# A change to a kernel

A Trainium2 kernel in Tile. Each change is traced through the code before it is run; then its result is given, and at the end why.

## The inputs

From the reference program:

~~~python
kernel_name = 'mk_seq_postln_d1_jaxref_r4_a786d5'
_drawn_inputs = setup_inputs
def setup_inputs(seed: int=0):
    np.random.seed(seed)
    _w = jnp.asarray
    def _L0_attn_setup():
        import jax, jax.numpy as jnp
        import numpy as np
        B, N, E, H = (2, 512, 256, 16)
        D = E // H
        LN_EPS = 1e-05
        key = jax.random.key(seed)
        k1, k2 = jax.random.split(key)
        x = jax.random.normal(k1, (B, N, E), dtype=jnp.float32)
        gamma = jnp.ones((E,), dtype=jnp.float32)
        beta = jnp.zeros((E,), dtype=jnp.float32)
        w_qkv = jax.random.normal(k2, (3 * E, E), dtype=jnp.float32) * E ** (-0.5)
        return {'x': x, 'gamma': gamma, 'beta': beta, 'w_qkv': w_qkv}
    _L0_attn_in = _L0_attn_setup()
    def _L0_ffn_setup():
        import jax, jax.numpy as jnp
        import numpy as np
        D_IN, D_HID = (256, 1024)
        def _ternary(key, shape):
            return jax.random.randint(key, shape, -1, 2).astype(jnp.float32)
        def _tlin(x, w, s):
            return jnp.einsum('bsi,oi->bso', x, w) * s
        key = jax.random.key(seed)
        ks = jax.random.split(key, 12)
        inv = lambda fan: 1.0 / np.sqrt(fan).astype(np.float32)
        return {'x': jax.random.normal(ks[0], (4, 512, D_IN), dtype=jnp.float32), 'w1_w': _ternary(ks[1], (D_HID, D_IN)), 'w1_s': jax.random.uniform(ks[2], (D_HID,), dtype=jnp.float32) * inv(D_IN), 'w2_w': _ternary(ks[3], (D_HID, D_IN)), 'w2_s': jax.random.uniform(ks[4], (D_HID,), dtype=jnp.float32) * inv(D_IN), 'h1_w': _ternary(ks[5], (D_HID, D_HID)), 'h1_s': jax.random.uniform(ks[6], (D_HID,), dtype=jnp.float32) * inv(D_HID), 'h2_w': _ternary(ks[7], (D_HID, D_HID)), 'h2_s': jax.random.uniform(ks[8], (D_HID,), dtype=jnp.float32) * inv(D_HID), 'w3_w': _ternary(ks[9], (D_IN, D_HID)), 'w3_s': jax.random.uniform(ks[10], (D_IN,), dtype=jnp.float32) * inv(D_HID)}
    _L0_ffn_in = _L0_ffn_setup()
    _d = {'L0_attn_x': _L0_attn_in['x'], 'L0_attn_gamma': _L0_attn_in['gamma'], 'L0_attn_beta': _L0_attn_in['beta'], 'L0_attn_w_qkv': _L0_attn_in['w_qkv'], 'L0_ffn_w1_w': _L0_ffn_in['w1_w'], 'L0_ffn_w1_s': _L0_ffn_in['w1_s'], 'L0_ffn_w2_w': _L0_ffn_in['w2_w'], 'L0_ffn_w2_s': _L0_ffn_in['w2_s'], 'L0_ffn_h1_w': _L0_ffn_in['h1_w'], 'L0_ffn_h1_s': _L0_ffn_in['h1_s'], 'L0_ffn_h2_w': _L0_ffn_in['h2_w'], 'L0_ffn_h2_s': _L0_ffn_in['h2_s'], 'L0_ffn_w3_w': _L0_ffn_in['w3_w'], 'L0_ffn_w3_s': _L0_ffn_in['w3_s']}
    _x0 = _d['L0_attn_x']
    _d['L0_attn_x'] = jax.random.normal(jax.random.fold_in(jax.random.key(seed), 1), (1, 4096, 256), dtype=_x0.dtype)
    del _x0
    return _d
def setup_inputs(seed=0):
    import zlib
    import numpy as np
    out = dict(_drawn_inputs(seed))
    spreads = {'L0_attn_gamma': (1.0, 0.2), 'L0_attn_beta': (0.0, 0.1)}
    factors = {'L0_ffn_w1_w': 8.0,
     'L0_ffn_w1_s': 8.0,
     'L0_ffn_w2_w': 8.0,
     'L0_ffn_w2_s': 8.0,
     'L0_ffn_h1_w': 8.0,
     'L0_ffn_h1_s': 8.0,
     'L0_ffn_h2_w': 8.0,
     'L0_ffn_h2_s': 8.0,
     'L0_ffn_w3_w': 8.0,
     'L0_ffn_w3_s': 8.0}
    for name, (base, spread) in spreads.items():
        noise = np.random.default_rng([zlib.crc32(name.encode()), seed]).standard_normal(out[name].shape)
        drawn = base * np.exp(spread * noise) if base else spread * noise
        out[name] = jnp.asarray(drawn.astype(out[name].dtype))
    for name, factor in factors.items():
        out[name] = (out[name] * factor).astype(out[name].dtype)
    return out
~~~

## The kernel

This version passes the check below. Parts that the changes do not touch are left out, as marked.

~~~python
from contextlib import ExitStack, contextmanager
import concourse.bass as bass
import concourse.tile as tile
from concourse import mybir
from concourse.masks import make_identity
F32 = mybir.dt.float32
FR = mybir.dt.float32r
AF = mybir.ActivationFunctionType
ALU = mybir.AluOpType
AX = mybir.AxisListType
PSUM = bass.MemoryType.PSUM
DRAM = bass.MemoryType.DRAM
N, E, H, D = 4096, 256, 16, 16
HID = 1024
HALF = 512
EPS = 1e-5
P = 128
B = 512
NB = N // B
NQ = H // 4
KR = 50
QB = 4
EXTRA = 5.0
HOLD = 6
KEEP = 3
PATIENCE = 4
BACK = 0.06
PB = 7
SLOTS = 2
ROW = 3
EARLY = 2.0
ORDER = (0, 1, 2, 3, 4, 6, 7, 5)
FIRST = 2
MM = 0.233
TRANSPOSE = 0.14
BLOCK = 84.0
NEG = -3e38
WEIGHTS = (("w1T", 2, HID), ("w2T", 2, HID), ("h1T", 8, HID), ("h2T", 8, HID), ("w3T", 8, E))
def tokens(ap):
    return ap.rearrange("(t p) e -> p t e", p=P)
class Layer:
    def __init__(self, tc, a):
        self.tc, self.nc, self.a = tc, tc.nc, a
        self.last = {}
    def pool(self, ctx, name, bufs=1, **kw):
        return ctx.enter_context(self.tc.tile_pool(name=name, bufs=bufs, reuse_waits="tile", **kw))
    def after(self, inst, name):
        self.tc.add_manual_dep(
            inst, name, mybir.DependencyInfo(mybir.DependencyClass.NoSync, mybir.DependencyReason.DATA),
            reason="in order",
        )
    @contextmanager
    def in_order(self, *engines):
        block = self.nc.cur_bb.bb
        start = len(block.instructions)
        yield
        last = {}
        for i in block.instructions[start:]:
            if i.engine in engines and "DMA" not in type(i).__name__:
                if i.engine in last:
                    self.after(i, last[i.engine])
                last[i.engine] = i.name
    def chain(self, key):
        inst = self.nc.cur_bb.bb.instructions[-1]
        if key in self.last:
            self.after(inst, self.last[key])
        self.last[key] = inst.name
    def run(self):
        tc, nc, a = self.tc, self.nc, self.a
        with ExitStack() as ctx:
            dram = self.pool(ctx, "dram", space=DRAM)
            cst = self.pool(ctx, "cst")
            self.small = self.pool(ctx, "small", 4)
            self.qaug = [dram.tile([H, 48, B], F32, name=f"qaug{b}") for b in range(NB)]
            self.kaug = [dram.tile([H, KR, B], F32, name=f"kaug{b}") for b in range(NB)]
            self.vaug = [dram.tile([NQ, P, 4, 4, D + 1], F32, name=f"vaug{b}") for b in range(NB)]
            self.attn = [dram.tile([B, E], F32, name=f"attn{b}") for b in range(NB)]
            self.ident = cst.tile([P, P], F32, name="ident")
            make_identity(nc, self.ident)
            self.mhalf = cst.tile([P, 4], F32, name="mhalf")
            nc.gpsimd.memset(self.mhalf, -0.5)
            self.wbad = cst.tile([P, 22], F32, name="wbad")
            self.wseq = (
                [("glu", g, 0) for g in range(4)]
                + [(n, g, k) for n in ("h1T", "h2T") for g in range(4) for k in range(2)]
                + [("w3T", 0, k) for k in range(2)]
            )
            self.sc = {}
            for n in ("w1_s", "w2_s", "h1_s", "h2_s"):
                self.sc[n] = cst.tile([P, 8], F32, name=n)
            self.w1_half = cst.tile([P, 8], F32, name="w1_half")
            self.w12 = cst.tile([P, 8], F32, name="w12")
            self.s3 = cst.tile([P, E], F32, name="s3")
            own = mybir.EngineType
            with ExitStack() as fctx, self.in_order(own.PE, own.DVE, own.Activation, own.Pool):
                self.layer(fctx)
            bad = self.verdict(cst)
            with tc.If(bad > 0), ExitStack() as gctx:
                self.general(gctx)
    def scales(self):
        for n, t in self.sc.items():
            self.nc.sync.dma_start(t, self.a[n].rearrange("(c p) -> p c", p=P))
        self.nc.gpsimd.tensor_scalar(self.w1_half, self.sc["w1_s"], 0.5, None, ALU.mult)
        self.nc.gpsimd.tensor_tensor(self.w12, self.w1_half, self.sc["w2_s"], ALU.mult)
        s3 = self.a["w3_s"].rearrange("(o f) -> o f", o=1)
        self.nc.sync.dma_start(self.s3, s3.broadcast_to([P, E]))
    def norm_steps(self, dst, src):
        nc, small = self.nc, self.small
        mv, rs, mr = (small.tile([P, 4, n], F32, name=name) for n, name in ((2, "mv"), (1, "rs"), (1, "mr")))
        def stats(ts):
            for t in ts:
                st = small.tile([P, 6], F32, name="st")
                nc.vector.bn_stats(st, src[:, t])
                nc.vector.bn_aggr(mv[:, t], st)
        def scale():
            ve = small.tile([P, 4], F32, name="ve")
            nc.gpsimd.tensor_scalar(ve, mv[:, :, 1], EPS, None, ALU.add)
            nc.gpsimd.tensor_tensor(rs[:, :, 0], ve, self.mhalf, ALU.pow)
        def shift():
            nc.vector.scalar_tensor_tensor(mr[:, :, 0], mv[:, :, 0], -1.0, rs[:, :, 0], ALU.mult, ALU.mult)
        def apply(ts):
            for t in ts:
                nc.scalar.activation(dst[:, t], src[:, t], AF.Identity, bias=mr[:, t], scale=rs[:, t])
        return (
            (2, lambda: stats((0, 1))), (0, lambda: stats((2, 3))), (0, scale), (2, shift),
            (0, lambda: apply((0, 1))), (0, lambda: apply((2, 3))),
        )
    def layernorm(self, dst, src):
        for _, step in self.norm_steps(dst, src):
            step()
    def defer(self, lane, fn, delay=0, patience=None):
        if self.tail:
            return fn()
        self.lanes[lane].append([delay, patience, fn])
    def chore(self, ripe):
        done = False
        names = list(self.lanes)
        turn = self.clock % len(names)
        for name in names[turn:] + names[:turn]:
            lane = self.lanes[name]
            if not lane:
                continue
            c = lane[0]
            if c[0] > 0:
                c[0] -= 1
            elif done:
                continue
            elif c[1] is None or ripe or c[1] <= 0:
                lane.pop(0)
                c[2]()
                done = True
            else:
                c[1] -= 1
    def settle(self, lane, left=0):
        if self.tail or len(self.lanes[lane]) <= left:
            return
        while len(self.lanes[lane]) > left:
            yield None, True
        until = self.clock + 2
        while self.clock < until:
            yield None, True
    def take(self, what):
        while what in self.busy and not self.tail:
            yield None, True
        self.busy.add(what)
    def free(self, what):
        self.busy.discard(what)
    def projections(self, ctx):
        nc, a, ps = self.nc, self.a, self.ps
        one = self.pool(ctx, "p1", side="right")
        wk = self.pool(ctx, "pw", 2, side="right")
        def fetch(b):
            xb = wk.tile([P, 4, E], F32, name="xb")
            nc.sync.dma_start(xb, tokens(a["x"][b * B : (b + 1) * B]))
            return xb
        def front(b, xb):
            xn = wk.tile([P, 2, B], F32, name="xn", bufs=1)
            for c in range(2):
                tp = ps.tile([P, B], F32, name="m", tag="m")
# ... lines 180 to 185 left out
            xh = wk.tile([P, 2, B], FR, name="xh")
            nc.vector.tensor_copy(xh, xn)
            xl = wk.tile([P, 2, B], FR, name="xl")
            nc.vector.tensor_tensor(xl, xn, xh.bitcast(F32), ALU.subtract)
            parts[b] = xh, xl
        w = one.tile([P, 2, 3 * E], F32, name="wqkv")
        nc.scalar.dma_start(w, a["wqkvT"].rearrange("(k p) f -> p k f", p=P))
        gam = one.tile([P, 2], F32, name="gam")
        nc.scalar.dma_start(gam, a["gamma"].rearrange("(c p) -> p c", p=P))
        bet = one.tile([P, 2], F32, name="bet")
        nc.scalar.dma_start(bet, a["beta"].rearrange("(c p) -> p c", p=P))
        parts = {}
# ... lines 198 to 202 left out
        wh = one.tile([P, 2, 3 * E], FR, name="wh")
        nc.vector.tensor_copy(wh, w)
        wl = one.tile([P, 2, 3 * E], FR, name="wl")
        nc.vector.tensor_tensor(wl, w, wh.bitcast(F32), ALU.subtract)
        ones = one.tile([32, B], F32, name="ones")
        nc.gpsimd.memset(ones, 1.0)
        vst = [one.tile([P, NQ, 4, 4, D + 1], F32, name=f"vst{i}") for i in range(2)]
# ... lines 210 to 212 left out
        for b in range(NB):
            xh, xl = parts.pop(b)
            prods = [(wh, xh, c) for c in range(2)] + [(wl, xh, c) for c in range(2)] + [(wh, xl, c) for c in range(2)]
            for off, dst, order in ((E, self.kaug, (0, 0, 1)), (0, self.qaug, (0, 1, 0))):
                kp = ps.tile([P, 2, B], F32, name="s", tag="s", bufs=3)
# ... lines 218 to 222 left out
                kh = wk.tile([P, 2, B], FR, name="kh")
                nc.scalar.copy(kh, kp)
                kl = wk.tile([P, 2, B], FR, name="kl")
# ... lines 226 to 242 left out
            vps = ps.tile([P, 4, E], F32, name="s", tag="s", bufs=3)
# ... lines 244 to 255 left out
    def layer(self, ctx):
        nc = self.nc
        actx, pctx, fctx = ExitStack(), ExitStack(), ctx
        ctx = actx
        one = self.pool(ctx, "a1")
        small = self.pool(ctx, "as", 3)
        mk = self.pool(ctx, "mk", 2)
# ... lines 263 to 266 left out
        ps = self.ps = self.pool(ctx, "aps", space=PSUM)
        self.projected = -1
        self.clock = 0
        self.hold = 0
        self.saving = 0
        self.lanes = {"next": [], **{i: [] for i in range(SLOTS)}}
        self.busy = set()
        self.live = 0
        self.next = self.spare = None
        self.tail = False
        self.ahead = 0.0
        finished = set()
        queue = list(ORDER[:-1])
        slots = [None] * SLOTS
        turn = 0
        project = self.projections(pctx)
        def piece():
            nonlocal project, turn
            if project:
                for x in project:
                    return x
                project = None
                pctx.close()
                self.feed_pools(fctx)
            for _ in range(SLOTS):
                if not slots[turn] and self.next and not self.lanes["next"]:
                    slots[turn] = self.feed(*self.next, turn)
                    self.next = None
                if slots[turn]:
                    x = next(slots[turn], None)
                    if x is None:
                        slots[turn] = None
                    elif x[0] is not None:
                        return x
                turn = (turn + 1) % SLOTS
            return None, True
        def prepare():
            if not project and not self.next and queue and queue[0] in finished and self.live < 3:
                if "at" not in self.busy:
                    b = queue.pop(0)
                    self.next = b, self.start(b)
            self.more = bool(queue or self.next)
        while self.projected < FIRST - 1:
            piece()
        half = P // 2
        pick_f = wk.tile([P, 2, P], F32, name="ao")
        nc.gpsimd.memset(pick_f, 0.0)
        tri_f = wk.tile([P, P], F32, name="ao")
# ... lines 315 to 326 left out
        pick = one.tile([P, 2, P], FR, name="pick")
        nc.vector.tensor_copy(pick, pick_f)
        tri = one.tile([P, P], FR, name="tri")
        nc.vector.tensor_copy(tri, tri_f)
        opsum = ps.tile([P, B], F32, name="opsum")
        nc.vector.memset(opsum, 0.0)
        self.scales()
        steps = [(qb, qd) for qb in ORDER for qd in range(NQ)]
# ... lines 335 to 338 left out
        loaded, tiles = {"m": 0, "s": 0}, {}
        def fetch(kind, key):
            seq = order[kind]
            j = seq.index(key)
            while loaded[kind] < min(j + 2, len(seq)) and seq[loaded[kind]][2] <= self.projected:
                qb, qd, kb = nxt = seq[loaded[kind]]
                kt = (mk if kind == "m" else sk).tile([P, 2, B], FR, name=kind + "k")
# ... lines 346 to 351 left out
                if kind == "s":
                    vt = sk.tile([P, 4, 4, D + 1], F32, name="vk")
# ... lines 354 to 360 left out
        def row_max(qb, qd):
            qt = qtile[qb, qd] = qp.tile([P, 2, B], FR, name="qt")
# ... lines 363 to 367 left out
            mp = small.tile([P, 2, 2, 4, NB], F32, name="mp")
            nc.gpsimd.memset(mp, NEG)
            for kb in range(qb + 1):
                kt, _ = fetch("m", (qb, qd, kb))
                for t in range(4):
                    k1 = (t + 1) * P if kb == qb else B
                    for r in range(2):
                        m = ps.tile([P, 2, B], F32, name="s", tag="s", bufs=3)
# ... lines 376 to 390 left out
            mx = small.tile([P, 2, 2, 4], F32, name="mx")
            nc.vector.tensor_reduce(mx.rearrange("p e r t -> p r e t"), mp, AX.X, ALU.max)
            def rows():
                tr = ps.tile([P, 2, B], F32, name="s", tag="s", bufs=3)[:, 0]
                nc.tensor.transpose(tr[:16, :P], mx.rearrange("p e r t -> p (e r t)"), self.ident)
                nm = small.tile([16, P], F32, name="nm", bufs=1)
                nc.scalar.mul(nm, tr[:16, :P], -1.0)
                hl = small.tile([16, 2, P], FR, name="hl", bufs=1)
# ... lines 399 to 408 left out
        def scores(qb, qd, kb, t):
# ... lines 410 to 413 left out
            for r in range(2):
                s = ps.tile([P, 2, B], F32, name="s", tag="s", bufs=3)
# ... lines 416 to 420 left out
                p = pp.tile([P, 2, B], F32, name="p")
# ... lines 422 to 430 left out
        def product(qb, qd, kb, t, first, last, pt):
# ... lines 432 to 440 left out
            osb = wk.tile([P, B], F32, name="osb", bufs=1)
            (nc.vector.tensor_copy if self.hold else nc.scalar.copy)(osb, opsum)
            def divide():
                tr = ps.tile([P, 2, B], F32, name="s", tag="s", bufs=3)[:, 0]
# ... lines 445 to 447 left out
                rl = small.tile([P, 4, 4], F32, name="rl")
                nc.vector.reciprocal(rl, trv[:, :, :, D])
                if qb == ORDER[-1]:
                    if qd == 0:
                        assert "at" not in self.busy
                        self.busy.add("at")
                        self.final = self.fk.tile([P, 4, E], F32, name="at")
                    ao = self.final[:, :, qd * 64 : (qd + 1) * 64].rearrange("p t (j d) -> p t j d", d=D)
                else:
                    ao = wk.tile([P, 4, 4, D], F32, name="ao")
# ... lines 458 to 466 left out
        begun, now, wa, wb = 0, 0, 0.0, 0.0
        size = [4 * qb + 2.5 for qb, _ in steps]
        left = sum(4 * (qb + 1) for qb, _ in steps)
        ends = 4 * (steps[-1][0] + 1) * NQ
        whole = left - sum(4 * (qb + 1) for qb, _ in steps[: NQ * FIRST])
        self.done = 0.0
        lead = 0.0
        pending = []
        def ahead():
            nonlocal begun, wa
            for s in steps:
                while self.projected < s[0]:
                    piece()
                for w in row_max(*s):
                    wa += w
                    yield
                begun += 1
        def behind():
            nonlocal now, wb, lead, left
            for i, (qb, qd) in enumerate(steps):
                now = i
                grow = size[i + 1] - size[i] if i + 1 < len(steps) else 0
                extra = min(EXTRA, 0.8 * size[i])
                lead = size[i] + extra
                yield False
                units = [(kb, t) for kb in [qb] + list(range(qb)) for t in range(4)]
                for n, u in enumerate(units):
                    lead = size[i] + grow * n / len(units) + extra
                    for pt in scores(qb, qd, *u):
                        wb += (4 - u[1]) / 8 if u[0] == qb else 0.5
                        self.ahead = max(0.0, self.ahead - BACK)
                        if len(pt) == 2:
                            left -= 1
                            pending.append((self.clock, qb, qd, *u, n == 0, n + 1 == len(units), pt))
                        yield True
        def products(n):
            for _ in range(n):
                _, *x = pending.pop(0)
                product(*x)
                if x[5]:
                    break
# ... lines 508 to 527 left out
        maxima, exps = ahead(), behind()
        next(exps)
        row, starting, more = 0, True, True
        while more:
            can_m = begun < min(now + QB - 1, len(steps))
            full = self.saving and len(pending) >= KEEP
            can_s = not (self.hold or full) or not can_m
            if starting:
                can_s = can_s and begun > now and not any(f.__name__ == "rows" for _, f in late)
            if can_m and (wa < wb + lead + self.ahead or not can_s):
                next(maxima, None)
                self.hold = max(0, self.hold - 1)
            elif can_s:
                if 2 * len(pending) + 2 > PB:
                    products(1)
                got = next(exps, None)
                more = got is not None
                starting = got is False
                if got is not True:
                    continue
# ... lines 548 to 552 left out
        while pending:
            products(1)
        while late:
            late.pop(0)[1]()
        early = self.spare is not None
        if early:
            self.finish()
        while queue or self.next or any(slots) or any(self.lanes.values()):
            self.clock += 1
            prepare()
            self.chore(True)
            piece()
        if self.spare is None:
            self.reserve(0)
        if not early:
            self.finish()
        actx.close()
        self.tail = True
        self.tacts = self.pool(fctx, "ta", 4)
        self.traw = self.pool(fctx, "tr", 2)
        self.tps = self.pool(fctx, "tps", 8, space=PSUM)
        for _ in self.feed(ORDER[-1], self.loaded, self.spare):
            pass
    def feed_pools(self, ctx):
        self.fw = [self.pool(ctx, f"fw{i}", 3, side="right") for i in range(SLOTS)]
        self.fa = self.pool(ctx, "fa", 4, side="right")
        self.fk = self.pool(ctx, "fk", side="right")
        self.ft = self.pool(ctx, "ft", 2, side="right")
        self.wtiles = [[], []]
    def weights(self, slot, n):
        while len(self.wtiles[slot]) < min(n, len(self.wseq)):
            wt = self.fw[slot].tile([P, 4, 256], FR, name="wt")
            for dst, src in self.sources(len(self.wtiles[slot]), wt):
                self.nc.gpsimd.dma_start(dst, src)
            self.wtiles[slot].append(wt)
        return self.wtiles[slot]
    def load(self, b):
        self.live += 1
        x1 = self.fk.tile([P, 4, E], F32, name="x1", bufs=3)
        self.nc.sync.dma_start(x1, tokens(self.a["x"][b * B : (b + 1) * B]))
        return x1
    def start(self, b):
        nc = self.nc
        self.busy.add("at")
        x1 = self.load(b)
        at = self.fk.tile([P, 4, E], F32, name="at")
        nc.sync.dma_start(at, tokens(self.attn[b]))
        def total():
            nc.gpsimd.tensor_tensor(x1, x1, at, ALU.add)
            self.free("at")
        self.defer("next", total, 7)
        for delay, step in self.norm_steps(x1, x1):
            self.defer("next", step, delay)
        return x1
    def reserve(self, slot):
        self.spare = slot
        self.loaded = self.load(ORDER[-1])
        self.weights(slot, 2)
    def finish(self):
        self.nc.vector.tensor_tensor(self.loaded, self.loaded, self.final, ALU.add)
        self.nc.sync.dma_start(tokens(self.attn[ORDER[-1]]), self.final)
        self.layernorm(self.loaded, self.loaded)
    def sources(self, j, wt):
        n, g, k = self.wseq[j]
        cols = slice(256 * g, 256 * (g + 1))
        view = lambda name: self.a[name].rearrange("(k p) c -> p k c", p=P)
        if n == "glu":
            return [(wt[:, 2 * i : 2 * i + 2], view(("w1T", "w2T")[i])[:, :, cols]) for i in range(2)]
        return [(wt, view(n)[:, 4 * k : 4 * k + 4, cols])]
    def inspect(self, j, wt):
        nc = self.nc
        raw = self.traw.tile([P, 4, 256], F32, name="raw")
        for dst, src in self.sources(j, raw):
            nc.sync.dma_start(dst, src)
        nc.vector.scalar_tensor_tensor(
            raw, raw, 1.0, wt.bitcast(F32), ALU.mult, ALU.not_equal, accum_out=self.wbad[:, j : j + 1]
        )
    def feed(self, b, x1, slot):
        nc, a, sc, fk, ft = self.nc, self.a, self.sc, self.fk, self.ft
        def bank():
            if self.tail:
                return self.tps.tile([P, B], F32, name="bank")
            return self.ps.tile([P, B], F32, name="m", tag="m")
        def spent(c, stop=False):
            self.done += c
            return c, stop
        def pause(n):
            until = self.clock + n
            while self.clock < until and not self.tail:
                yield None, True
        def split(src, hi, lo):
            eng = nc.vector if self.tail else nc.gpsimd
            eng.tensor_copy(hi, src)
            eng.tensor_tensor(lo, src, hi.bitcast(F32), ALU.subtract)
        def gelu(raw):
            for r in raw:
                nc.scalar.activation(r, r, AF.Gelu)
                self.chain("table")
            self.saving -= 1
            self.hold = HOLD
            self.ahead += HOLD / 2
        def parted(r, h, c):
            split(r, *(x[:, c % 4] for x in h[c // 4]))
            if c % 2:
                self.free(f"raw{c // 2}")
        def pair(pool=None):
            return [(pool or self.fa).tile([P, 4, B], FR, name=f"act{slot}") for _ in range(2)]
        fresh = not self.wtiles[slot]
        self.weights(slot, 2)
        if fresh:
            yield from pause(5)
        yield from self.take("x")
        xh = fk.tile([P, 2, B], FR, name="xh")
        xl = fk.tile([P, 2, B], FR, name="xl")
# ... lines 667 to 675 left out
        for c in range(8):
            if c % 4 == 0:
                h.append(pair())
            wt = self.weights(slot, c // 2 + 2)[c // 2]
            cols = slice(P * (c % 2), P * (c % 2) + P)
            for i in range(2):
                while self.hold and not self.tail:
                    yield None, True
                s = bank()
                for k in range(2):
                    for n, x in enumerate((xh, xl)):
                        nc.tensor.matmul(s, wt[:, 2 * i + k, cols], x[:, k], start=k == n == 0, stop=k == n == 1)
                if i == 0:
                    th = ft.tile([P, B], F32, name="th", bufs=3)
                    nc.scalar.activation(th, s, AF.Tanh, scale=self.w1_half[:, c : c + 1])
                    nc.vector.scalar_tensor_tensor(th, th, 1.0, s, ALU.add, ALU.mult)
                else:
                    nc.vector.scalar_tensor_tensor(th, s, self.w12[:, c : c + 1], th, ALU.mult, ALU.mult)
                    split(th, *(x[:, c % 4] for x in h[-1]))
                yield spent(4 * MM, True)
            if self.tail and c % 2:
                self.inspect(c // 2, wt)
        self.free("x")
        yield from pause(2)
        for j, sn in ((4, "h1_s"), (12, "h2_s")):
            parts, h = h, []
            raw = []
            for c in range(8):
                if not self.tail and c % 2 == 0:
                    yield from self.take(f"raw{c // 2}")
                    raw.append(self.fa.tile([P, 2, B], F32, name=f"raw{c // 2}", bufs=1))
                g = j + 2 * (c // 2)
# ... lines 708 to 720 left out
                if self.tail:
                    if c % 2:
                        for k in range(2):
                            self.inspect(g + k, wts[k])
                    if c % 4 == 0:
                        h.append(pair(self.tacts if j == 4 else None))
                    th = ft.tile([P, B], F32, name="th", bufs=3)
                    nc.scalar.activation(th, s, AF.Gelu, scale=sc[sn][:, c : c + 1])
                    split(th, *(x[:, c % 4] for x in h[-1]))
                else:
                    if self.hold:
                        nc.vector.tensor_scalar(raw[c // 2][:, c % 2], s, sc[sn][:, c : c + 1], None, ALU.mult)
                    else:
                        nc.scalar.activation(raw[c // 2][:, c % 2], s, AF.Identity, scale=sc[sn][:, c : c + 1])
                    if c == 7:
                        self.saving += 1
                        h = [pair(), pair()]
                        self.defer(slot, lambda raw=raw: gelu(raw), 0, PATIENCE)
                        for i in range(8):
                            self.defer(slot, lambda i=i, raw=raw, h=h: parted(raw[i // 2][:, i % 2], h, i))
                yield spent(8 * MM, True)
            if not self.tail:
                self.weights(slot, g + 5)
        yield from self.settle(slot)
        wts = self.weights(slot, 22)[20:]
        for u in range(2):
            yp = bank().rearrange("p (t e) -> p t e", e=E)
# ... lines 748 to 758 left out
            ys = ft.tile([P, 2, E], F32, name="th", bufs=3)
            nc.vector.tensor_tensor(ys, yp, self.s3.unsqueeze(1).to_broadcast([P, 2, E]), ALU.mult)
            half = x1[:, 2 * u : 2 * u + 2]
            nc.gpsimd.tensor_tensor(half, half, ys, ALU.add)
            yield spent(8 * MM, True)
        if self.tail:
            for k in range(2):
                self.inspect(20 + k, wts[k])
        for delay, step in self.norm_steps(x1, x1):
            self.defer(slot, step, delay)
        def leave():
            nc.sync.dma_start(tokens(a["out"][b * B : (b + 1) * B]), x1)
            self.live -= 1
        self.defer(slot, leave)
        self.wtiles[slot] = []
        if self.tail:
            return
        if self.more:
            self.weights(slot, 2)
        elif self.spare is None:
            self.reserve(slot)
    def general(self, ctx):
        nc, a, sc = self.nc, self.a, self.sc
        fk = self.fk = self.pool(ctx, "fkg")
        fw = self.pool(ctx, "fwg")
        hp = self.pool(ctx, "hpg", 16)
        tmp = self.pool(ctx, "tmpg", 3)
        ps = self.pool(ctx, "fpsg", 8, space=PSUM)
        w = []
        for name, kc, cols in WEIGHTS:
            w.append(fw.tile([P, kc, cols], F32, name=name))
            nc.sync.dma_start(w[-1], a[name].rearrange("(k p) c -> p k c", p=P))
        w1, w2, h1, h2, w3 = w
        bank = lambda: ps.tile([P, B], F32, name="bank")
        def product(wt, c, parts):
            out = bank()
            for k, v in enumerate(parts):
                nc.tensor.matmul(out, wt[:, k, c * P : (c + 1) * P], v, start=k == 0, stop=k == len(parts) - 1)
            return out
        self.tail = True
        for b in range(NB):
            x1 = fk.tile([P, 4, E], F32, name="x1")
            nc.sync.dma_start(x1, tokens(a["x"][b * B : (b + 1) * B]))
            at = fk.tile([P, 4, E], F32, name="at")
            nc.sync.dma_start(at, tokens(self.attn[b]))
            nc.gpsimd.tensor_tensor(x1, x1, at, ALU.add)
            self.layernorm(x1, x1)
            xt = fk.tile([P, 2, B], F32, name="xt")
            for c in range(2):
                tp = bank()
                for t in range(4):
                    nc.tensor.transpose(tp[:, t * P : (t + 1) * P], x1[:, t, c * P : (c + 1) * P], self.ident)
                nc.scalar.copy(xt[:, c], tp)
            xs = [xt[:, k] for k in range(2)]
            h = []
            for c in range(8):
                s1, s2 = product(w1, c, xs), product(w2, c, xs)
                g = tmp.tile([P, B], F32, name="g")
                nc.scalar.activation(g, s1, AF.Silu, scale=sc["w1_s"][:, c : c + 1])
                h.append(hp.tile([P, B], F32, name="h"))
                nc.vector.scalar_tensor_tensor(h[-1], s2, sc["w2_s"][:, c : c + 1], g, ALU.mult, ALU.mult)
            for wt, sn in ((h1, "h1_s"), (h2, "h2_s")):
                parts, h = h, []
                for c in range(8):
                    s = product(wt, c, parts)
                    h.append(hp.tile([P, B], F32, name="h"))
                    nc.scalar.activation(h[-1], s, AF.Gelu, scale=sc[sn][:, c : c + 1])
            ys = fk.tile([P, 4, E], F32, name="ys")
            for u in range(2):
                yp = bank().rearrange("p (t e) -> p t e", e=E)
                for t in range(2):
                    q = (2 * u + t) * P
                    for k, v in enumerate(h):
                        nc.tensor.matmul(yp[:, t], v[:, q : q + P], w3[:, k], start=k == 0, stop=k == len(h) - 1)
                nc.vector.tensor_tensor(
                    ys[:, 2 * u : 2 * u + 2], yp, self.s3.unsqueeze(1).to_broadcast([P, 2, E]), ALU.mult
                )
            nc.gpsimd.tensor_tensor(ys, ys, x1, ALU.add)
            self.layernorm(ys, ys)
            nc.sync.dma_start(tokens(a["out"][b * B : (b + 1) * B]), ys)
    def verdict(self, cst):
        nc = self.nc
        with ExitStack() as ctx:
            ps = self.pool(ctx, "vps", space=PSUM)
            bad = cst.tile([P, 1], F32, name="bad")
            nc.vector.tensor_reduce(bad, self.wbad, AX.X, ALU.add)
            one = cst.tile([P, 1], F32, name="one")
            nc.vector.memset(one, 1.0)
            tot = ps.tile([1, 1], F32, name="tot")
            nc.tensor.matmul(tot, bad, one, start=True, stop=True)
            cnt = cst.tile([1, 1], mybir.dt.int32, name="cnt")
            nc.vector.tensor_scalar(cnt, tot, 0.0, None, ALU.not_equal)
        return nc.values_load(cnt[0:1, 0:1], min_val=0, max_val=1)
_S = ["w1_s", "w2_s", "h1_s", "h2_s", "w3_s"]
_W = {"w1T": "L0_ffn_w1_w", "w2T": "L0_ffn_w2_w", "h1T": "L0_ffn_h1_w", "h2T": "L0_ffn_h2_w", "w3T": "L0_ffn_w3_w"}
def kernel(**inputs):
# ... lines 855 to 870 left out
    aps = {
        k[:-3]: nc.dram_tensor(k, v.shape, mybir.dt.from_np(v.dtype), kind="ExternalInput").ap()
        for k, v in arrays.items()
    }
    aps["out"] = nc.dram_tensor("out", (N, E), F32, kind="ExternalOutput").ap()
# ... lines 876 to 880 left out
~~~

## The check

Each version is built for the chip and then run in the instruction-level simulator with its race detector on. The run must end, and the outputs must be finite and agree with the reference within bounds. A version can fail by a data race, a semaphore race, a deadlock, NaN or inf, wrong values, a read of memory that it has not written, or a refusal by the build. The simulator fills memory that was never written with NaN and refuses most reads of bytes that still belong to an earlier tile. Tile gives a tile its slot at its first write; tiles of one tag take their slots in the order in which the code first writes them, while other ready work may be reordered; a deadlock over slots is found when the kernel is built.

## Change 1, to the kernel above

~~~diff
--- before.py
+++ after.py
@@ -129,8 +129,6 @@
         for _, step in self.norm_steps(dst, src):
             step()
     def defer(self, lane, fn, delay=0, patience=None):
-        if self.tail:
-            return fn()
         self.lanes[lane].append([delay, patience, fn])
     def chore(self, ripe):
         done = False
@@ -143,16 +141,16 @@
             c = lane[0]
             if c[0] > 0:
                 c[0] -= 1
-            elif done:
+            elif done and name != "check":
                 continue
             elif c[1] is None or ripe or c[1] <= 0:
                 lane.pop(0)
                 c[2]()
-                done = True
+                done = done or name != "check"
             else:
                 c[1] -= 1
     def settle(self, lane, left=0):
-        if self.tail or len(self.lanes[lane]) <= left:
+        if len(self.lanes[lane]) <= left:
             return
         while len(self.lanes[lane]) > left:
             yield None, True
@@ -160,7 +158,7 @@
         while self.clock < until:
             yield None, True
     def take(self, what):
-        while what in self.busy and not self.tail:
+        while what in self.busy:
             yield None, True
         self.busy.add(what)
     def free(self, what):
@@ -269,11 +267,10 @@
         self.clock = 0
         self.hold = 0
         self.saving = 0
-        self.lanes = {"next": [], **{i: [] for i in range(SLOTS)}}
+        self.lanes = {"next": [], "check": [], **{i: [] for i in range(SLOTS)}}
         self.busy = set()
         self.live = 0
-        self.next = self.spare = None
-        self.tail = False
+        self.next = self.spare = self.loaded = None
         self.ahead = 0.0
         finished = set()
         queue = list(ORDER[:-1])
@@ -305,7 +302,13 @@
                 if "at" not in self.busy:
                     b = queue.pop(0)
                     self.next = b, self.start(b)
-            self.more = bool(queue or self.next)
+            if project or queue or self.next:
+                return
+            if self.loaded is None and self.live < 3:
+                self.loaded = self.load(ORDER[-1])
+            if self.spare is None and not all(slots):
+                self.spare = slots.index(None)
+                self.weights(self.spare, 2)
         while self.projected < FIRST - 1:
             piece()
         half = P // 2
@@ -527,19 +530,23 @@
             return n
         maxima, exps = ahead(), behind()
         next(exps)
-        row, starting, more = 0, True, True
+        row, starting, more, checked = 0, True, True, False
         while more:
             can_m = begun < min(now + QB - 1, len(steps))
             full = self.saving and len(pending) >= KEEP
             can_s = not (self.hold or full) or not can_m
             if starting:
                 can_s = can_s and begun > now and not any(f.__name__ == "rows" for _, f in late)
+            if begun == len(steps) and not checked:
+                checked = True
+                self.inspect(mk)
             if can_m and (wa < wb + lead + self.ahead or not can_s):
                 next(maxima, None)
                 self.hold = max(0, self.hold - 1)
             elif can_s:
                 if 2 * len(pending) + 2 > PB:
                     products(1)
+                self.hold = max(0, self.hold - 1)
                 got = next(exps, None)
                 more = got is not None
                 starting = got is False
@@ -554,7 +561,7 @@
             products(1)
         while late:
             late.pop(0)[1]()
-        early = self.spare is not None
+        early = self.loaded is not None
         if early:
             self.finish()
         while queue or self.next or any(slots) or any(self.lanes.values()):
@@ -562,26 +569,20 @@
             prepare()
             self.chore(True)
             piece()
-        if self.spare is None:
-            self.reserve(0)
+        prepare()
         if not early:
             self.finish()
         actx.close()
-        self.tail = True
-        self.tacts = self.pool(fctx, "ta", 4)
-        self.traw = self.pool(fctx, "tr", 2)
-        self.tps = self.pool(fctx, "tps", 8, space=PSUM)
-        for _ in self.feed(ORDER[-1], self.loaded, self.spare):
-            pass
+        self.closing(fctx)
     def feed_pools(self, ctx):
         self.fw = [self.pool(ctx, f"fw{i}", 3, side="right") for i in range(SLOTS)]
         self.fa = self.pool(ctx, "fa", 4, side="right")
         self.fk = self.pool(ctx, "fk", side="right")
         self.ft = self.pool(ctx, "ft", 2, side="right")
         self.wtiles = [[], []]
-    def weights(self, slot, n):
+    def weights(self, slot, n, both=False):
         while len(self.wtiles[slot]) < min(n, len(self.wseq)):
-            wt = self.fw[slot].tile([P, 4, 256], FR, name="wt")
+            wt = self.fw[(slot + len(self.wtiles[slot]) * both) % SLOTS].tile([P, 4, 256], FR, name="wt")
             for dst, src in self.sources(len(self.wtiles[slot]), wt):
                 self.nc.gpsimd.dma_start(dst, src)
             self.wtiles[slot].append(wt)
@@ -604,10 +605,6 @@
         for delay, step in self.norm_steps(x1, x1):
             self.defer("next", step, delay)
         return x1
-    def reserve(self, slot):
-        self.spare = slot
-        self.loaded = self.load(ORDER[-1])
-        self.weights(slot, 2)
     def finish(self):
         self.nc.vector.tensor_tensor(self.loaded, self.loaded, self.final, ALU.add)
         self.nc.sync.dma_start(tokens(self.attn[ORDER[-1]]), self.final)
@@ -619,31 +616,37 @@
         if n == "glu":
             return [(wt[:, 2 * i : 2 * i + 2], view(("w1T", "w2T")[i])[:, :, cols]) for i in range(2)]
         return [(wt, view(n)[:, 4 * k : 4 * k + 4, cols])]
-    def inspect(self, j, wt):
+    def inspect(self, pool):
         nc = self.nc
-        raw = self.traw.tile([P, 4, 256], F32, name="raw")
-        for dst, src in self.sources(j, raw):
-            nc.sync.dma_start(dst, src)
-        nc.vector.scalar_tensor_tensor(
-            raw, raw, 1.0, wt.bitcast(F32), ALU.mult, ALU.not_equal, accum_out=self.wbad[:, j : j + 1]
-        )
+        for j in range(len(self.wseq)):
+            pair = []
+            def load(j=j, pair=pair):
+                pair.append(pool.tile([P, 2, B], FR, name="mk").bitcast(F32).rearrange("p a (b c) -> p (a b) c", c=256))
+                for dst, src in self.sources(j, pair[0]):
+                    nc.sync.dma_start(dst, src)
+            def compare(j=j, pair=pair):
+                raw = pair[0].rearrange("p a b -> p (a b)")
+                hi = pool.tile([P, 2, B], FR, name="mk").rearrange("p a b -> p (a b)")
+                nc.vector.tensor_copy(hi, raw)
+                nc.vector.scalar_tensor_tensor(
+                    raw, raw, 1.0, hi.bitcast(F32), ALU.mult, ALU.not_equal, accum_out=self.wbad[:, j : j + 1]
+                )
+            self.defer("check", load)
+            self.defer("check", compare, 1)
     def feed(self, b, x1, slot):
         nc, a, sc, fk, ft = self.nc, self.a, self.sc, self.fk, self.ft
         def bank():
-            if self.tail:
-                return self.tps.tile([P, B], F32, name="bank")
             return self.ps.tile([P, B], F32, name="m", tag="m")
         def spent(c, stop=False):
             self.done += c
             return c, stop
         def pause(n):
             until = self.clock + n
-            while self.clock < until and not self.tail:
+            while self.clock < until:
                 yield None, True
         def split(src, hi, lo):
-            eng = nc.vector if self.tail else nc.gpsimd
-            eng.tensor_copy(hi, src)
-            eng.tensor_tensor(lo, src, hi.bitcast(F32), ALU.subtract)
+            nc.gpsimd.tensor_copy(hi, src)
+            nc.gpsimd.tensor_tensor(lo, src, hi.bitcast(F32), ALU.subtract)
         def gelu(raw):
             for r in raw:
                 nc.scalar.activation(r, r, AF.Gelu)
@@ -655,8 +658,8 @@
             split(r, *(x[:, c % 4] for x in h[c // 4]))
             if c % 2:
                 self.free(f"raw{c // 2}")
-        def pair(pool=None):
-            return [(pool or self.fa).tile([P, 4, B], FR, name=f"act{slot}") for _ in range(2)]
+        def pair():
+            return [self.fa.tile([P, 4, B], FR, name=f"act{slot}") for _ in range(2)]
         fresh = not self.wtiles[slot]
         self.weights(slot, 2)
         if fresh:
@@ -679,7 +682,7 @@
             wt = self.weights(slot, c // 2 + 2)[c // 2]
             cols = slice(P * (c % 2), P * (c % 2) + P)
             for i in range(2):
-                while self.hold and not self.tail:
+                while self.hold:
                     yield None, True
                 s = bank()
                 for k in range(2):
@@ -693,15 +696,13 @@
                     nc.vector.scalar_tensor_tensor(th, s, self.w12[:, c : c + 1], th, ALU.mult, ALU.mult)
                     split(th, *(x[:, c % 4] for x in h[-1]))
                 yield spent(4 * MM, True)
-            if self.tail and c % 2:
-                self.inspect(c // 2, wt)
         self.free("x")
         yield from pause(2)
         for j, sn in ((4, "h1_s"), (12, "h2_s")):
             parts, h = h, []
             raw = []
             for c in range(8):
-                if not self.tail and c % 2 == 0:
+                if c % 2 == 0:
                     yield from self.take(f"raw{c // 2}")
                     raw.append(self.fa.tile([P, 2, B], F32, name=f"raw{c // 2}", bufs=1))
                 g = j + 2 * (c // 2)
@@ -718,29 +719,18 @@
                         )
                     if k == 3:
                         yield spent(8 * MM)
-                if self.tail:
-                    if c % 2:
-                        for k in range(2):
-                            self.inspect(g + k, wts[k])
-                    if c % 4 == 0:
-                        h.append(pair(self.tacts if j == 4 else None))
-                    th = ft.tile([P, B], F32, name="th", bufs=3)
-                    nc.scalar.activation(th, s, AF.Gelu, scale=sc[sn][:, c : c + 1])
-                    split(th, *(x[:, c % 4] for x in h[-1]))
+                if self.hold:
+                    nc.vector.tensor_scalar(raw[c // 2][:, c % 2], s, sc[sn][:, c : c + 1], None, ALU.mult)
                 else:
-                    if self.hold:
-                        nc.vector.tensor_scalar(raw[c // 2][:, c % 2], s, sc[sn][:, c : c + 1], None, ALU.mult)
-                    else:
-                        nc.scalar.activation(raw[c // 2][:, c % 2], s, AF.Identity, scale=sc[sn][:, c : c + 1])
-                    if c == 7:
-                        self.saving += 1
-                        h = [pair(), pair()]
-                        self.defer(slot, lambda raw=raw: gelu(raw), 0, PATIENCE)
-                        for i in range(8):
-                            self.defer(slot, lambda i=i, raw=raw, h=h: parted(raw[i // 2][:, i % 2], h, i))
+                    nc.scalar.activation(raw[c // 2][:, c % 2], s, AF.Identity, scale=sc[sn][:, c : c + 1])
+                if c == 7:
+                    self.saving += 1
+                    h = [pair(), pair()]
+                    self.defer(slot, lambda raw=raw: gelu(raw), 0, PATIENCE)
+                    for i in range(8):
+                        self.defer(slot, lambda i=i, raw=raw, h=h: parted(raw[i // 2][:, i % 2], h, i))
                 yield spent(8 * MM, True)
-            if not self.tail:
-                self.weights(slot, g + 5)
+            self.weights(slot, g + 5)
         yield from self.settle(slot)
         wts = self.weights(slot, 22)[20:]
         for u in range(2):
@@ -761,9 +751,6 @@
             half = x1[:, 2 * u : 2 * u + 2]
             nc.gpsimd.tensor_tensor(half, half, ys, ALU.add)
             yield spent(8 * MM, True)
-        if self.tail:
-            for k in range(2):
-                self.inspect(20 + k, wts[k])
         for delay, step in self.norm_steps(x1, x1):
             self.defer(slot, step, delay)
         def leave():
@@ -771,12 +758,91 @@
             self.live -= 1
         self.defer(slot, leave)
         self.wtiles[slot] = []
-        if self.tail:
-            return
-        if self.more:
-            self.weights(slot, 2)
-        elif self.spare is None:
-            self.reserve(slot)
+        self.weights(slot, 2)
+    def closing(self, ctx):
+        nc, a, sc, slot, x1 = self.nc, self.a, self.sc, self.spare, self.loaded
+        ps = self.pool(ctx, "lps", 8, space=PSUM)
+        acts = self.fa, self.pool(ctx, "la", 4)
+        tmp = self.pool(ctx, "lt", 4)
+        def bank():
+            return ps.tile([P, B], F32, name="bank")
+        def weights(j, n):
+            return self.weights(slot, j + n + 4, True)[j : j + n]
+        def split(src, hi, lo):
+            nc.vector.tensor_copy(hi, src)
+            nc.vector.tensor_tensor(lo, src, hi.bitcast(F32), ALU.subtract)
+        def outputs(i):
+            return [[acts[i].tile([P, 4, B], FR, name=f"act{slot}") for _ in range(2)] for _ in range(2)]
+        weights(0, 2)
+        xh, xl = (self.fk.tile([P, 2, B], FR, name=name) for name in ("xh", "xl"))
+        for c in range(2):
+            tp = bank()
+            for t in range(4):
+                nc.tensor.transpose(tp[:, t * P : (t + 1) * P], x1[:, t, c * P : (c + 1) * P], self.ident)
+            nc.scalar.copy(xh[:, c], tp)
+            nc.vector.tensor_tensor(xl[:, c], tp, xh[:, c].bitcast(F32), ALU.subtract)
+        h = outputs(0)
+        for c in range(8):
+            (wt,) = weights(c // 2, 1)
+            cols = slice(P * (c % 2), P * (c % 2) + P)
+            banks = [bank(), bank()]
+            for i, s in enumerate(banks):
+                for k in range(2):
+                    for n, x in enumerate((xh, xl)):
+                        nc.tensor.matmul(s, wt[:, 2 * i + k, cols], x[:, k], start=k == n == 0, stop=k == n == 1)
+            th = tmp.tile([P, B], F32, name="th")
+            nc.scalar.activation(th, banks[0], AF.Tanh, scale=self.w1_half[:, c : c + 1])
+            nc.vector.scalar_tensor_tensor(th, th, 1.0, banks[0], ALU.add, ALU.mult)
+            nc.vector.scalar_tensor_tensor(th, banks[1], self.w12[:, c : c + 1], th, ALU.mult, ALU.mult)
+            split(th, *(x[:, c % 4] for x in h[c // 4]))
+        for i, (j, sn) in enumerate(((4, "h1_s"), (12, "h2_s"))):
+            parts, h = h, outputs(1 - i)
+            for g in range(4):
+                wts = weights(j + 2 * g, 2)
+                banks = [bank(), bank()]
+                for k in range(2):
+                    for c, s in enumerate(banks):
+                        for kk in range(4):
+                            for n, x in enumerate(parts[k]):
+                                nc.tensor.matmul(
+                                    s, wts[k][:, kk, c * P : (c + 1) * P], x[:, kk],
+                                    start=k == kk == n == 0, stop=k == n == 1 and kk == 3,
+                                )
+                for c, s in enumerate(banks):
+                    o = 2 * g + c
+                    th = tmp.tile([P, B], F32, name="th")
+                    nc.scalar.activation(th, s, AF.Gelu, scale=sc[sn][:, o : o + 1])
+                    split(th, *(x[:, o % 4] for x in h[o // 4]))
+        wts = weights(20, 2)
+        banks = [bank()[:, :E] for _ in range(4)]
+        out = tokens(a["out"][ORDER[-1] * B : (ORDER[-1] + 1) * B])
+        mv = tmp.tile([P, 4, 2], F32, name="mv")
+        for k in range(2):
+            for t, yp in enumerate(banks):
+                for kk in range(4):
+                    for n, x in enumerate(h[k]):
+                        nc.tensor.matmul(
+                            yp, x[:, kk, t * P : (t + 1) * P], wts[k][:, kk],
+                            start=k == kk == n == 0, stop=k == n == 1 and kk == 3,
+                        )
+        for t, yp in enumerate(banks):
+            ys = tmp.tile([P, E], F32, name="ys")
+            nc.vector.tensor_tensor(ys, yp, self.s3, ALU.mult)
+            nc.vector.tensor_tensor(x1[:, t], x1[:, t], ys, ALU.add)
+            st = tmp.tile([P, 6], F32, name="st")
+            nc.vector.bn_stats(st, x1[:, t])
+            nc.vector.bn_aggr(mv[:, t], st)
+            if t % 2:
+                two = slice(t - 1, t + 1)
+                ve, rs, mr = (tmp.tile([P, 2], F32, name=name) for name in ("ve", "rs", "mr"))
+                nc.gpsimd.tensor_scalar(ve, mv[:, two, 1], EPS, None, ALU.add)
+                nc.gpsimd.tensor_tensor(rs, ve, self.mhalf[:, :2], ALU.pow)
+                nc.vector.scalar_tensor_tensor(mr, mv[:, two, 0], -1.0, rs, ALU.mult, ALU.mult)
+                for i in range(2):
+                    nc.scalar.activation(
+                        x1[:, t - 1 + i], x1[:, t - 1 + i], AF.Identity, bias=mr[:, i : i + 1], scale=rs[:, i : i + 1]
+                    )
+                nc.sync.dma_start(out[:, two], x1[:, two])
     def general(self, ctx):
         nc, a, sc = self.nc, self.a, self.sc
         fk = self.fk = self.pool(ctx, "fkg")
@@ -795,7 +861,6 @@
             for k, v in enumerate(parts):
                 nc.tensor.matmul(out, wt[:, k, c * P : (c + 1) * P], v, start=k == 0, stop=k == len(parts) - 1)
             return out
-        self.tail = True
         for b in range(NB):
             x1 = fk.tile([P, 4, E], F32, name="x1")
             nc.sync.dma_start(x1, tokens(a["x"][b * B : (b + 1) * B]))
~~~

### Trace

**Step 1. The diff, in order.**
- `defer`, `settle`, `take`: the `self.tail` escapes go.
- `chore`: lane `"check"` may run beside one other lane and does not set `done`.
- `layer`: `lanes` gains `"check"`; `loaded` starts as None.
- `prepare`: it now picks `loaded` and `spare`, replacing `self.more` and `reserve`.
- Main loop: `self.inspect(mk)` runs once at `begun == len(steps)`; `hold` is also decremented before an exp.
- End: `early` tests `loaded`; `closing(fctx)` replaces the tail feed.
- `weights`: `both` alternates between `fw[0]` and `fw[1]`.
- `inspect`: takes [P,2,B] tiles of tag `mk`, loads weights, rounds a copy on VectorE, writes `wbad[:, j]`.
- `feed`: tail branches go; the end always calls `weights(slot, 2)`.
- `closing`: pools `lps` (8 banks), `la` (4), `lt` (4).
- `general`: loses `self.tail = True`.

**Step 2. Is every column of `wbad` written before `verdict`?** `wseq` has 4 + 16 + 2 = 22 entries and `wbad` is [P,22]. `steps` has 32 entries. Step 31 of `behind` starts only when `begun > now`, so `begun` is 32 before `more` can end, and the `inspect` test sits above the branches. It queues 44 closures. The drain loop runs while `any(self.lanes.values())`, so all 44 are traced before `actx.close()` frees `mk`. `verdict` reads afterwards. All 22 columns have a writer.

**Step 3. Can the `mk` slots block or leak old data?** `mk` has bufs 2. At `begun == 32` every `row_max` has been traced, so no K tile of that tag is still to be written. The order is raw0, hi0, raw1, hi1. raw1 needs raw0 released, whose last access is compare 0, traced before load 1. hi1 needs hi0, also last read in compare 0. `pair=pair` and `j=j` bind per iteration. Load j precedes compare j in one FIFO lane, and the delay of 1 only separates them. There is no cycle.

**Step 4. Are the views of `inspect` right?** [P,2,512] under `"p a (b c) -> p (a b) c"`, c=256, gives [P,4,256] over contiguous bytes. A GLU source writes `wt[:, 0:2]` and `wt[:, 2:4]`; the others write all four, so 1024 elements are defined. `hi` is 1024 float32r elements written by `tensor_copy`. The comparison has two SBUF inputs on all 128 partitions, so the start quadrants agree. The weights are -8, 0 and 8, kept exactly by rounding, so the count should be 0 and `general` is skipped.

**Step 5. Does the new `chore` lose work?** Suppose `"check"` is reached first: it runs and `done` stays False, so a second lane may run. If lane 0 ran first, `done` is True and `"check"` still runs. Within a lane order is FIFO, so `total`, the norm steps and `leave` keep their order.

**Step 6. Can the removed tail tests make an endless generator?** `feed` is now only driven by `piece`, with `self.clock` advanced in the drain loop; `closing` uses neither `take` nor `pause`. `while self.hold` in GLU existed before with tail False. The added decrement only lowers `hold`. The pacing lines 508 to 527 and 548 to 552 are left out, so exact turns cannot be counted. This stays a small doubt, together with the `"at" not in self.busy` assertion.

**Step 7. `loaded`, `spare` and `x1`.** The x1 tag has 3 buffers. `load` runs only at `live < 3`, and `leave` lowers `live` after tracing the output DMA. `prepare` returns while `queue` or `self.next` holds work, so the picked slot receives no later feed. When the drain ends, `live` is 0 and both slots are None; the final `prepare()` fills whatever is missing. `finish` runs once: early if `loaded` existed before the drain, otherwise after. In both cases `loaded` exists.

**Step 8. Weight slots in `closing`.** The spare's tiles 0 and 1 are already in `fw[slot]`. `weights(0, 2)` asks for 6: tile 2 to `fw[slot]`, 3 to the other, 4 to `fw[slot]`, 5 to the other. `fw[slot]` then has sequence 0,1,2,4 over 3 slots, not an even 3/3 split. Does tile 4 deadlock? It waits for tile 0, read by GLU c=0 and c=1. Those matmuls need xh, xl and tile 0, none of which needs tile 4. Tile 6 waits for tile 1, tile 8 for tile 2, tile 10 for tile 4, always an earlier-consumed tile. Last trip: tiles 20 and 21 wait for 14 and 15, read at h2 group g=1. The closing's own GpSimd arithmetic is only in the final norm, and `finish`'s GpSimd steps come earlier. The DMAs are excluded from `in_order`'s edges. The other pool's two unread prefetches have their write as sole accessor and then release. The suspicion closes.

**Step 9. Activations.** `outputs(0)` gives four `fa` tiles; h1 writes four `la` tiles; h2 calls `outputs(0)` again. Its first write waits for the GLU outputs' last h1 reader, which precedes every h2 matmul. In h1, g=0, `wts` are entries 4 and 5, k=0 and 1, matching `parts[k]`, chunks 4k+kk. In a middle trip g=2, o is 4 and 5, in h[1] positions 0 and 1. At g=3, o is 6 and 7. All eight chunks of hi and lo are written.

**Step 10. PSUM.** `lps` holds 8 one-bank tiles after `aps` closes. Each pair of interleaved groups has separate banks with one `start` each. The four w3 outputs use four banks at 256 columns. The Trainium skill's PSUM page says a first matmul clears bits over its whole bank, so separate banks matter here, and they are separate. Each VectorE instruction has at most one PSUM tensor, and GpSimd reads none.

**Step 11. Final norm.** At t=1, `two` is 0:2 and both `mv` rows have been written by `bn_aggr`. `ve`, `rs` and `mr` are [P,2], and `mhalf[:, :2]` is written at the start. ScalarE applies rows 0 and 1, then the DMA sends them. At t=3 the same holds for rows 2 and 3. The residual is the normalised `loaded`, as before, and the GLU product retains the 0.5 through `w12`.

**Step 12. Space and leftover names.** `la` equals the old `ta` at 32 KiB. `lt` is 4×2 KiB for `th`, 4×1 KiB for `ys` and small tiles, against the old `tr` at 8 KiB, so growth is a few KiB, after `actx` is closed. No printed line still reads `self.tail`, `self.more` or `reserve`.

**Step 13. Weighing.** No fault was found. The riskiest access is the weight prefetch across the two `fw` pools, closed by `self.fw[(slot + len(self.wtiles[slot]) * both) % SLOTS]`, whose reused slots always belong to earlier-consumed tiles. The remaining doubt is pacing in left-out lines. The forecast is a pass.

Verdict before the run: it passes the check (chance of passing: 84 in 100).

### Result

The version passed the check. It also gave the right result on a Trainium2 chip.

## Why change 1 passed

A near version was refused by the build:

~~~text
ValueError: Not enough space for pool "lt" with 12.625 kb per partition, max_allocated=0 in MemoryType.SB. There was 7.3125 kb per partition left
  Pool allocated at kernel.py:46
  line 941, in kernel: Layer(tc, aps).run()
  line 70, in run: with ExitStack() as ctx:
~~~

From that version to this one:

~~~diff
--- before.py
+++ after.py
@@ -142,10 +142,10 @@
             if c[0] > 0:
                 c[0] -= 1
-            elif done:
+            elif done and name != "check":
                 continue
             elif c[1] is None or ripe or c[1] <= 0:
                 lane.pop(0)
                 c[2]()
-                done = True
+                done = done or name != "check"
             else:
                 c[1] -= 1
@@ -547,4 +547,5 @@
                 if 2 * len(pending) + 2 > PB:
                     products(1)
+                self.hold = max(0, self.hold - 1)
                 got = next(exps, None)
                 more = got is not None
@@ -762,5 +763,5 @@
         nc, a, sc, slot, x1 = self.nc, self.a, self.sc, self.spare, self.loaded
         ps = self.pool(ctx, "lps", 8, space=PSUM)
-        acts = [self.pool(ctx, f"la{i}", 2) for i in range(2)]
+        acts = self.fa, self.pool(ctx, "la", 4)
         tmp = self.pool(ctx, "lt", 4)
         def bank():
@@ -772,5 +773,5 @@
             nc.vector.tensor_tensor(lo, src, hi.bitcast(F32), ALU.subtract)
         def outputs(i):
-            return [[acts[i].tile([P, 4, B], FR, name=f"act{part}") for part in range(2)] for _ in range(2)]
+            return [[acts[i].tile([P, 4, B], FR, name=f"act{slot}") for _ in range(2)] for _ in range(2)]
         weights(0, 2)
         xh, xl = (self.fk.tile([P, 2, B], FR, name=name) for name in ("xh", "xl"))
~~~

The easiest place to break is SBUF space in `closing`, which opens its pools while `fa` and the other `feed_pools` pools remain open.

The near version opened `la0` and `la1` with 2 buffers each and named tiles `act{part}`, which makes two tags. One [P, 4, B] tile is 8 KiB per partition, so each pool took 2 × 2 × 8 = 32 KiB, together 64 KiB. Its message says `lt` needed 12.625 KiB and 7.3125 KiB was left. That need recounts: `th` 4 × 2, `ys` 4 × 1, and `mv`, `st`, `ve`, `rs`, `mr` at 32 bytes × 4 each, 0.625 in all.

This version writes `acts = self.fa, self.pool(ctx, "la", 4)` and names the tiles `act{slot}`. The `la` pool has one tag, 32 KiB. The `fa` half reuses a tag that `pair` already gave four slots, so it adds nothing. With the rest unchanged, 39.3125 KiB is left before `lt` and 26.6875 KiB after it; these two figures are derived, not printed. The rule that tiles of one tag share `bufs` slots is Tile's, and the limit comes from the message.

Reuse of `fa` is safe because h1 writes `la` through `outputs(1 - i)`, and h2 returns to `fa` after h1 has read the GLU tiles. The `hold` and `chore` differences do not bear on the message.

The trace in hindsight. Steps 9 and 12 carried the result: the alternation between `fa` and `la`, and the growth of `lt` over the old `tr`, 12.625 − 8 = 4.625 KiB. Neither noticed that the name `act{slot}` keeps the `fa` half free of new space, and no total was formed.

Step 7 is false in one place: "When the drain ends, `live` is 0". If `loaded` was taken before or during the drain, `load` has raised `live` and no `leave` lowers it, so it is 1. The conclusion holds, since `prepare` needs only `live < 3`.

Step 13 says the reused weight slots always belong to earlier-consumed tiles. In the other `fw` pool, two of the reused slots hold the prefetches that nothing reads, as step 8 itself notes; those tiles are released after their write, so the conclusion holds.

Step 6 rested on left-out pacing lines; the pass settles that doubt for this program.

To carry over. When a closing phase opens pools beside ones still open, add up buffers × tags × tile bytes for each, and check that a tile drawn from an existing pool uses a name that pool already has.
